# A change to a kernel

A Trainium2 kernel in raw Bass. Each change is traced through the code before it is run; then its result is given, and at the end why.

## The inputs

From the reference program:

~~~python
kernel_name = 'mk_xattn_ffn_d1_seqx_r4_b57ee9'
~~~

The reference program's inputs, by name, type and shape:

~~~text
x: float32 [32, 256, 256]
ctx_1024: float32 [32, 256, 256]
fside_Bx1xSxS2_0: float32 [32, 1, 256, 256]
L0_xattn_Wq: float32 [1024, 256]
L0_xattn_Wk: float32 [1024, 256]
L0_xattn_Wv: float32 [1024, 256]
L0_xattn_Wo: float32 [256, 1024]
L0_ffn_input_ids: int32 [2, 128]
L0_ffn_gate_w: float32 [16, 256]
L0_ffn_gate_b: float32 [16]
L0_ffn_w13: float32 [16, 256, 256]
L0_ffn_w2: float32 [16, 256, 128]
L0_ffn_w13_s: float32 [256, 256]
L0_ffn_w2_s: float32 [256, 128]
~~~

## The kernel

This version passes the check below. Parts that the changes do not touch are left out, as marked.

~~~python
from contextlib import ExitStack
import concourse.bass as bass
from concourse import mybir
F32 = mybir.dt.float32
F32R = mybir.dt.float32r
U32 = mybir.dt.uint32
I32 = mybir.dt.int32
BF16 = mybir.dt.bfloat16
ALU = mybir.AluOpType
ACT = mybir.ActivationFunctionType
AXX = mybir.AxisListType.X
P = 128
EPS = 1e-5
TOPK = 4
ROUTE_SCALE = 2.5
BIG = 3.0e38
DMA = 16
# ... lines 18 to 20 left out
BATCH_TOKENS = 256
# ... lines 22 to 24 left out
GROUP_START = [sum(GROUP_BATCHES[:g]) for g in range(GROUPS + 1)]
EARLY = GROUP_START[-1] - 1
SET_BATCHES = 2
SET_TILES = SET_BATCHES * BATCH_TILES
SETS = GROUP_START[-1] // SET_BATCHES
GROUP_SETS = [n // SET_BATCHES for n in GROUP_BATCHES]
FIRST_SET = [start // SET_BATCHES for start in GROUP_START]
# ... lines 32 to 35 left out
def units_filled(s):
    rows = (s - FIRST_SET[group_of(s)] + 1) * SET_BATCHES * BATCH_TOKENS * TOPK
    return ((rows + N_EXPERTS * (P - 1)) // P + 1) // 2
PAIRS_OF = [units_filled(FIRST_SET[g + 1] - 1) for g in range(GROUPS)]
TABLE_COLUMNS = [-(-2 * pairs // P) for pairs in PAIRS_OF]
# ... lines 41 to 45 left out
class Chain:
    def __init__(self, sem):
        self.sem, self.count = sem, 0
# ... lines 49 to 51 left out
    def here(self, eng):
        if self.count:
            eng.wait_ge(self.sem, self.count)
class Ring:
    def __init__(self, make_tensor, make_sem, name, size, shape, dt):
        self.tiles = [make_tensor(f"{name}{i}", shape, dt) for i in range(size)]
        self.sems = [make_sem(f"s_{name}{i}") for i in range(size)]
        self.size = size
    def tile(self, n):
        return self.tiles[n % self.size]
    def sem(self, n):
        return self.sems[n % self.size]
    def wait(self, eng, n):
        eng.wait_ge(self.sem(n), DMA * (n // self.size + 1))
def f32(ap):
    return ap.bitcast(F32)
def split_products(eng, out, left, right, first=True, last=True):
    eng.matmul(out, left[0], right[0], start=first, stop=False)
    eng.matmul(out, left[0], right[1], start=False, stop=False)
    return eng.matmul(out, left[1], right[0], start=False, stop=last)
class Shared:
    def __init__(self, ctx, nc, B, S, D, n_exp):
        def sb(name, shape, dt=F32):
            return ctx.enter_context(nc.sbuf_tensor(name, shape, dt))
        def sem(name):
            return ctx.enter_context(nc.semaphore(name))
        self.ident = sb("ident", [P, P])
# ... lines 79 to 85 stand in the diff
        self.tri, self.ones = sb("tri", [P, P], BF16), sb("ones", [P, P], BF16)
        self.tile_at = sb("tile_at", [P, max(TABLE_COLUMNS)])
        self.warm = sb("warm", [P, 1])
        self.s_tri, self.s_warm = sem("s_tri"), sem("s_warm")
        self.s_scat = [[sem(f"s_scat{g}_{i}") for i in range(2)] for g in range(GROUPS)]
        self.s_xnout = [sem(f"s_xnout{i}") for i in range(2)]
        self.s_ident, self.s_gate = sem("s_ident"), sem("s_gate")
        wv_at = -(-nc.sbuf_base // 32) * 32
        self.wv = [sb("wv" + part, [P, D // P, ATTENTION_WIDTH], F32R) for part in ("_hi", "_lo")]
        at = -(-nc.sbuf_base // 32) * 32
# ... lines 96 to 98 left out
        self.blocks = [nc.alloc_sbuf_tensor_at(f"block{n}", [P, TOPK * D], F32, offset=at + n * block)[:, :]
                       for n in range(len(self.wqk) * D // P * ATTENTION_WIDTH // (TOPK * D))]
# ... lines 101 to 104 left out
        self.raw += [(block[:, 0:D // P * h1], block[:, D // P * h1:D // P * h1 + D]) for block in self.blocks]
        self.x_third = [nc.alloc_sbuf_tensor_at(f"x_third{n}", [P, D // P, S], F32R, offset=wv_at + 4 * ((2 * n + 1) * ATTENTION_WIDTH + 512))
                        for n in range(2)]
        self.gate_third = nc.alloc_sbuf_tensor_at("gate_third", [P, S // P, EXPERT_WIDTH], F32, offset=wv_at + 4 * (512 + D))
# ... lines 109 to 115 stand in the diff
                            for g in range(GROUPS)]
        self.xn_rows = nc.dram_tensor("xn_rows", [EARLY, S, D], F32, kind="Internal").ap()
        self.router = Router(ctx, nc, self)
# ... lines 119 to 134 left out
    def scattered_here(self, eng, b):
        g = sum(b >= start for start in GROUP_START[1:GROUPS])
        turns = (b - GROUP_START[g]) // 2 + 1
        eng.wait_ge(self.s_scat[g][b % 2], BATCH_TILES * TOPK * DMA * turns)
class Router:
    LEAD = N_EXPERTS // 2
    def __init__(self, ctx, nc, shared):
        def sb(what, shape, dt=F32):
            return ctx.enter_context(nc.sbuf_tensor("r_" + what, shape, dt))
        def sem(what):
            return ctx.enter_context(nc.semaphore("r_" + what))
        self.shared = shared
# ... lines 147 to 161 left out
        self.gap, self.kept = sb("gap", [P, N_EXPERTS]), sb("kept", [P, N_EXPERTS])
# ... lines 163 to 167 left out
        self.s_weight, self.s_ended, self.s_slot = sem("weight"), sem("ended"), sem("slot")
        self.chain = Chain(sem("chain"))
        self.placing = Chain(sem("placing"))
# ... lines 171 to 179 left out
    def choose(self, dve, s, k):
# ... lines 181 to 192 left out
        elif k in (3, 4):
# ... lines 194 to 196 left out
        elif k in (5, 6):
# ... lines 198 to 202 left out
        elif k == 8:
            if s >= 2:
                dve.wait_ge(self.s_slot, s - 1)
# ... lines 206 to 243 left out
    PLACE_STEPS = 23
    def place(self, eng, chain, s, k):
        opens = s in FIRST_SET
        rank, count = self.pos[s % 2][:, 0:SET_TILES, :], self.pos[s % 2][:, SET_TILES, :]
        ends, room, following = self.ends[:, s, :], self.room[:, :], self.following[:, :]
        fresh, gap, kept, within = self.fresh[:, :], self.gap[:, :], self.kept[:, :], self.within[:, :, :]
# ... lines 250 to 300 left out
        elif k in (14, 15, 16):
# ... lines 302 to 319 left out
    def tabulate(self, dve, g):
# ... lines 321 to 323 left out
        count, turn, back = (a[:, :] for a in self.passed)
        dve.wait_ge(self.s_slot, FIRST_SET[g + 1])
        for q in range(TABLE_COLUMNS[g]):
# ... lines 327 to 335 left out
            at = sum(TABLE_COLUMNS[:g]) + q
# ... lines 337 to 341 left out
    shared.attention_operands = operands
def emit_attention(nc, shared, block, ident_dram, gate_wT, gate_b, iota, x, ctxT, mask, wqT, wkT, wvT, woT, x2, w13_sT, w2_sT, w13T, w2T):
    B, S, D = x.shape
# ... lines 345 to 347 left out
    NT = S // P
# ... lines 349 to 361 left out
    router = shared.router
# ... lines 363 to 378 left out
    scatter_at, step = {}, 0
# ... lines 380 to 386 left out
    scattered = 1 + max(b for b, t, j in scatter_at.values())
    reload_at = {step - 8: b for step, (b, t, j) in scatter_at.items() if t + j == 0}
    shared.scattered_before = scattered
# ... lines 390 to 395 left out
    with ExitStack() as ctx:
        def sb(name, shape, dt=F32):
            return ctx.enter_context(nc.sbuf_tensor(name, shape, dt))
        def sem(name):
            return ctx.enter_context(nc.semaphore(name))
# ... lines 401 to 418 left out
        def later_weights(g):
            return range(HALF + 2 * g, HALF + 2 * g + 2) if g < LATER_STEPS else ()
# ... lines 421 to 427 stand in the diff
        assert len(s_x2out) == x_in.size
        xn = shared.rows.tile(2)
# ... lines 430 to 458 left out
        sv = Ring(sb, sem, "sv", 2, [P, NT, D], F32)
# ... lines 460 to 466 left out
        s_bn2, s_agg2, s_veps2, s_rstd2, s_xn2 = (sem(n) for n in ("s_bn2", "s_agg2", "s_veps2", "s_rstd2", "s_xn2"))
# ... lines 468 to 477 left out
        s_pj, s_hi, s_pjfree = sem("s_pj"), sem("s_hi"), sem("s_pjfree")
        s_S, s_T, s_PV = sem("s_S"), sem("s_T"), sem("s_PV")
        s_max, s_exp, s_rinv, s_norm = sem("s_max"), sem("s_exp"), sem("s_rinv"), sem("s_norm")
# ... lines 481 to 483 left out
        uses, number = {}, {}
        def use(step, what):
# ... lines 486 to 528 left out
        assert len(V_STEPS) == 2 * NT == len(WO_STEPS)
        def qk_buf(pair):
            return pair % QK_RING
        def half(a):
            return slice(a * DH, (a + 1) * DH)
        def stacked_here(eng, pair, a):
            eng.wait_ge(s_qkst[pair % 2][a], 2 * DMA * (pair // 2 + 1))
        shared.finished = [(s_pj, len(number)), (shared.s_warm, 1), (router.s_weight, SETS - 1), (s_attlo, G // 2)]
        @block.sync
        def _(sp):
            def load_x(n):
                if n < B:
                    if n >= x_in.size:
                        sp.wait_ge(s_x2out[n % x_in.size], DMA * (n // x_in.size))
                        sp.wait_ge(s_xn2, NT * (min(n - x_in.size, EARLY - 1) + 1))
                    sp.dma_start(x_in.tile(n)[:, :, :], x[n].rearrange("(p t) d -> p t d", p=P)).then_inc(x_in.sem(n), DMA)
            def load_context(n):
                if n < B:
                    if n >= c_in.size:
                        sp.wait_ge(s_clo, n - c_in.size + 1)
                    elif n:
                        sp.wait_ge(s_wlo, ways.index(c_in.tile(n)) + 1)
                    sp.dma_start(c_in.tile(n)[:, :, :], ctxT[n].rearrange("(p k) s -> p k s", p=P)).then_inc(c_in.sem(n), DMA)
            def load_mask(n):
                if n < B:
                    if n >= 2:
                        sp.wait_ge(s_max, H * (n - 1))
                    elif n:
                        sp.wait_ge(s_wlo, ways.index(m_in.tile(n)) + 1)
# ... lines 558 to 566 left out
            def stack(pair):
                src, to = qk_sp[qk_buf(pair)], qk_st[pair % 2]
                sp.wait_ge(s_pjfree, number[("q", pair)] + 1)
# ... lines 570 to 577 left out
            def store(b):
                sp.wait_ge(s_pjfree, number[("wo", b, WO_LAST)] + 1)
                sp.dma_start(x2[b].rearrange("(p t) d -> p t d", p=P), x_in.tile(b)[:, :, :]).then_inc(
# ... lines 581 to 589 left out
            def store_normed(b):
                sp.wait_ge(s_xn2, NT * (b + 1))
                sp.dma_start(shared.xn_rows[b].rearrange("(p t) d -> p t d", p=P), xn2[b % 2][:, :, :]).then_inc(
                    shared.s_xnout[b % 2], DMA)
            def load_normed(b):
                sp.wait_ge(shared.s_xnout[b % 2], DMA * (b // 2 + 1))
                if b >= sv.size:
                    shared.scattered_here(sp, b - sv.size)
                sp.dma_start(sv.tile(b)[:, :, :], shared.xn_rows[b].rearrange("(p t) d -> p t d", p=P)).then_inc(sv.sem(b), DMA)
            load_x(0)
            load_context(0)
            sp.dma_start(ident[:, :], ident_dram).then_inc(shared.s_ident, DMA)
# ... lines 602 to 608 left out
            sp.wait_ge(s_wlo, ways.index(x_in.tile(1)) + 1)
# ... lines 610 to 612 left out
            sp.dma_start(shared.gate[:, :, :], gate_wT.rearrange("(k p) e -> p k e", p=P)).then_inc(shared.s_gate, DMA)
            sp.dma_start(shared.gate_b[:, :], gate_b.partition_broadcast(P)).then_inc(shared.s_gate, DMA)
            sp.dma_start(shared.iota[:, :], iota).then_inc(shared.s_gate, DMA)
            for g in steps:
# ... lines 617 to 627 left out
                if h == XN_OUT_STEP and 0 <= b - 2 < EARLY:
# ... lines 629 to 631 left out
                if g == SHARED_STEP - 6:
                    sp.wait_ge(s_clo, B)
                    for m, source in ((0, w13_sT.rearrange("(k p) n -> p k n", p=P)), (1, w2_sT)):
# ... lines 635 to 641 stand in the diff
                        shared.load_weights(sp, n, w13T, w2T)
                if 0 <= g - WEIGHTS_STEP < 4:
                    sp.wait_ge(s_pj, number[("q", B * NP - 1)] + 1)
# ... lines 645 to 653 left out
        def _(pool):
# ... lines 655 to 667 left out
            pool.wait_ge(router.s_lead, router.LEADS)
            def split_context(b):
                if b >= 2:
                    pool.wait_ge(s_pj, max(number[("k", b * NP - NP - 1)], number[("v", b - 2, 2 * NT - 1)]) + 1)
# ... lines 672 to 691 left out
            def apply_norm2(b, t):
                if t == 0:
                    pool.wait_ge(s_rstd2, b + 1)
                    if b >= 2:
                        pool.wait_ge(shared.s_xnout[b % 2], DMA * (b // 2))
                        pool.wait_ge(s_pj, number[("rT", b - 2)] + 1)
                pool.tensor_scalar(xn2[b % 2][:, t, :], x_in.tile(b)[:, t, :], mv2[:, t, 0:1], rstd2[:, t:t + 1],
                                   ALU.subtract, ALU.mult).then_inc(s_xn2, 1)
            def scatter(b, t, j):
                g = sum(b >= start for start in GROUP_START[1:GROUPS])
                if t + j == 0:
                    if b % SET_BATCHES == 0:
                        pool.wait_ge(router.s_slot, b // SET_BATCHES + 1)
# ... lines 705 to 712 left out
            for g in range(G):
# ... lines 714 to 727 left out
                last.then_inc(s_norm, 1)
# ... lines 729 to 738 left out
                for s, k in place_at.get(g, ()):
                    if k == 0:
                        pool.wait_ge(s_pjfree, number[("rk", s)] + 1)
# ... lines 742 to 747 left out
        def _(pe):
# ... lines 749 to 818 left out
            def scores(g):
# ... lines 820 to 824 left out
                for t in range(NT):
                    at = slice(t * P, (t + 1) * P)
# ... lines 827 to 838 left out
            def values(g):
                pair, a = divmod(g, 2)
                b, j = divmod(pair, NP)
                pe.wait_ge(s_ptlo, g + 1)
                if a == 0 and j % (NP // 2) == 0:
                    pe.wait_ge(s_pjfree, number[("v", b, NT - 1 if j == 0 else 2 * NT - 1)] + 1)
                if g >= 2:
                    pe.wait_ge(s_sum, g - 1)
                for k in range(NT):
                    for part in range(2):
                        last = pe.matmul(pV[g % 2][:, 0:S], V[:, k, j, 2 * a:2 * a + 2, :],
                                         PT[g % PT_RING][part][:, k, :], start=k + part == 0, stop=k == NT - 1 and part == 1)
                last.then_inc(s_PV, 1)
# ... lines 852 to 956 left out
        def _(dve):
# ... lines 958 to 984 left out
            def lo_part(what):
                kind, n = what[0], what[1]
                ps = pj[number[what] % 2]
                if kind == "lg":
                    dve.wait_ge(s_pj, number[what] + 1)
                    turn, at = divmod(n, SET_BATCHES)
# ... lines 991 to 1033 left out
                last.then_inc(s_pjfree, 1)
            def inverse_sums(g):
                r = g % E_RING
                dve.wait_ge(s_exp, g + 1)
                if g >= E_RING:
                    dve.wait_ge(s_norm, g - E_RING + 1)
# ... lines 1040 to 1050 left out
            for g in steps:
                b, h = divmod(g, H)
                if 0 <= g < G:
                    r = g % E_RING
                    dve.wait_ge(s_S, g + 1)
                    if g < E_RING:
                        dve.wait_ge(s_wlo, ways.index(E[g]) + 1)
                    if h == 0:
                        m_in.wait(dve, b)
                    if g >= E_RING:
                        dve.wait_ge(s_T, g - E_RING + 1)
# ... lines 1062 to 1107 left out
                if g == SHARED_STEP + 1:
                    dve.wait_ge(shared.s_swhi, 1)
                    for at, source in ((slice(0, 2 * EXPERT_WIDTH), c_in.tiles[0]), (slice(2 * EXPERT_WIDTH, None), shared.gate)):
                        dve.tensor_tensor(shared.sw13[1][:, :, at], source[:, :, :], f32(shared.sw13[0][:, :, at]), ALU.subtract)
                    dve.tensor_tensor(shared.sw2[1], c_in.tiles[1][:, 0, :], f32(shared.sw2[0]), ALU.subtract).then_inc(shared.s_swlo, 1)
# ... lines 1113 to 1123 left out
def emit_experts(nc, shared, block, x2, w13T, w2T, out):
    B, S, D = x2.shape
    N_EXP = w13T.shape[0]
    INTER = w2T.shape[1]
    NT, NK = S // P, D // P
    H1 = 2 * INTER
# ... lines 1130 to 1141 stand in the diff
            units.append(("sorted", g, k))
            while len(waiting) > ENDING and first_c[g] + k + 1 >= sorted_before(waiting[0] // SET_BATCHES) + 4 * (waiting[0] % SET_BATCHES) + 2:
                units.append(("dense", waiting.pop(0)))
    units += [("dense", b) for b in waiting]
    units.insert(LATE_AT, ("dense", LAST))
    assert count_of("dense", units) == B
    U = len(units)
    at_dense = {u[1]: i for i, u in enumerate(units) if u[0] == "dense"}
    at_sorted = {first_c[u[1]] + u[2]: i for i, u in enumerate(units) if u[0] == "sorted"}
# ... lines 1151 to 1167 stand in the diff
            scatter_at.setdefault(at + n * BATCH_STEPS // (NT * TOPK), []).append((b, n // TOPK, n % TOPK))
        at += BATCH_STEPS
    COMBINE = 4
    TILE_STEPS, LAST_STEPS, LANDED = 2.0, 1.2, 7
# ... lines 1172 to 1179 stand in the diff
        from_step = start + take
    gather_at = {}
    for n, step in enumerate(gather_of):
        gather_at.setdefault(step, []).append(n)
    PARK, SUM = "park", "sum"
    uses = []
    for b in range(B):
        i, first, last = at_dense[b], gather_of[b * NT], gather_of[b * NT + 1]
        if b in PARKED:
            uses.append((i + 3, i + 6, PARK, b))
            uses.append((first + 1, last + COMBINE + 2, SUM, b))
        else:
            uses.append((min(i + 3, first + 1), max(i + 6, last + COMBINE + 2), SUM, b))
    uses.sort()
    use_of = {u[2:]: n for n, u in enumerate(uses)}
    joins = {b: b not in PARKED for b in range(B)}
    loads_at, stores_at = {}, {}
    for n, (load, store, kind, b) in enumerate(uses):
# ... lines 1198 to 1212 stand in the diff
    def is_last(i):
        return is_a("dense", i) and units[i][1] == LAST
    def works(i):
        return 0 <= i < U and units[i][0] != "none"
    def worked(i):
        return sum(u[0] != "none" for u in units[:max(i, 0)])
    def sorted_number(i):
        return first_c[units[i][1]] + units[i][2]
# ... lines 1221 to 1224 left out
    with ExitStack() as ctx:
        def sb(name, shape, dt=F32):
            return ctx.enter_context(nc.sbuf_tensor(name, shape, dt))
        def sem(name):
            return ctx.enter_context(nc.semaphore(name))
        def pair_of(name, shape):
            return sb(name + "_hi", shape, F32R), sb(name + "_lo", shape, F32R)
        sorted_rows = shared.sorted_rows
        expert_rows = [nc.dram_tensor(f"expert_rows{g}", [2 * PAIRS_OF[g] * P, D], F32, kind="Internal").ap()
                       for g in range(GROUPS)]
        w13 = pair_of("w13", [P, N_EXP, NK, H1])
# ... lines 1236 to 1258 stand in the diff
        xT = [pair_of(f"exT{n}", [P, NK, S]) for n in range(2)] + [shared.x_third]
        gate_act = [sb(f"gate_act{n}", [P, NT, INTER]) for n in range(2)] + [shared.gate_third]
        NXT, NGA = len(xT), len(gate_act)
        hT = [pair_of(f"ehT{n}", [P, NT, P]) for n in range(2)] + [shared.hidden_third]
        NHT = len(hT)
        NYS = 3
        YS_BLOCK = 4
# ... lines 1266 to 1276 stand in the diff
        expert_of = sb("expert_of", [1, 2 * first_c[-1]], I32)
        pT = [ctx.enter_context(nc.psum_tensor(f"epT{n}", [P, NK, S], F32)) for n in range(2)]
        pG = [ctx.enter_context(nc.psum_tensor(f"epG{n}", [P, NT, H1], F32)) for n in range(2)]
# ... lines 1280 to 1284 left out
        s_norm = sem("e_norm")
        VARIANCE, INVERSE, SHIFT, NORMED = 1, 2, 3, 4
        s_T, s_xhi, s_xlo = sem("e_T"), sem("e_xhi"), sem("e_xlo")
# ... lines 1288 to 1290 left out
        s_rank, s_placed = sem("e_rank"), sem("e_placed")
# ... lines 1292 to 1299 left out
        def activated_free(eng, i):
# ... lines 1301 to 1303 left out
            elif earlier:
                eng.wait_ge(s_hlo, worked(earlier[-1]) + 1)
            elif worked(i) == NGA - 1:
                eng.wait_ge(s_w2lo, 1)
        def hidden_here(eng, i):
            if is_sorted(i):
                eng.wait_ge(s_hT, turned(i) + 1)
            else:
                eng.wait_ge(s_hid, worked(i) + 1)
# ... lines 1313 to 1316 left out
        def gate_part(i):
            return pG[worked(i) % 2][:, :, 0:INTER] if is_sorted(i) else pG[worked(i) % 2][:, 0, :].rearrange("p (t q) -> p t q", t=NT)
        def up_part(i):
            return pG[worked(i) % 2][:, :, INTER:H1] if is_sorted(i) else pG[worked(i) % 2][:, 1, :].rearrange("p (t q) -> p t q", t=NT)
        def split13(e, part):
            return w13[part][:, e, :, :]
        def split2(e, part):
            return w2[part][:, e, :]
# ... lines 1325 to 1331 stand in the diff
            for n in range(2):
                shared.scattered_here(eng, scattered - 1 - n)
                shared.cleared_here(eng, SETS - 1 - n)
        @block.sync
        def _(sp):
            def load_weights(e, held):
                sp.wait_ge(s_w13lo, held + 1)
                sp.wait_ge(s_w2lo, held + 1)
                shared.load_weights(sp, e, w13T, w2T)
# ... lines 1341 to 1365 stand in the diff
            def store_acc(use):
                kind, b = uses[use][2:]
# ... lines 1368 to 1371 left out
                sp.dma_start(rows_of(out[b] if kind == SUM else x2[b]), acc[acc_of[use]][:, :, :]).then_inc(s_accout[acc_of[use]], DMA)
            def load_sorted(i):
                g, k = units[i][1:]
                c = sorted_number(i)
                if k == 0:
# ... lines 1377 to 1384 stand in the diff
            def store_sorted(i):
                g, k = units[i][1:]
# ... lines 1387 to 1389 left out
                sp.dma_start(rows_of(expert_rows[g][(k - 1) * S:(k + 1) * S, :]), ys[q % NYS][:, :, :]).then_inc(s_yst[q % NYS], DMA)
            def load_to_scatter(b):
# ... lines 1392 to 1397 stand in the diff
                sp.wait_ge(router.s_ended, g + 1)
                for q in range(TABLE_COLUMNS[g]):
                    n, at = min(P, 2 * PAIRS_OF[g] - q * P), 2 * first_c[g] + q * P
                    column = sum(TABLE_COLUMNS[:g]) + q
# ... lines 1402 to 1408 stand in the diff
                    spread_experts(0)
                for e, held in again_at.get(i, ()):
                    load_weights(e, held)
                if i == TABLE_AT + 1:
                    spread_experts(1)
                if is_a("sorted", i + 6) and sorted_number(i + 6) % 2 == 0:
                    load_sorted(i + 6)
                if is_a("sorted", i - 5) and sorted_number(i - 5) % 2:
                    store_sorted(i - 5)
                for b in fetch_at.get(i, ()):
                    load_to_scatter(b)
                for use in stores_at.get(i, ()):
                    store_acc(use)
# ... lines 1422 to 1428 stand in the diff
            pool.memset(mhalf[:, :], -0.5).then_inc(s_const, 1)
            pool.wait_ge(s_const, 1)
            def inverse_std():
                pool.wait_ge(s_norm, VARIANCE)
                pool.tensor_tensor(rstd[:, :], veps[:, :], mhalf[:, :], ALU.pow).then_inc(s_norm, 1)
# ... lines 1434 to 1438 left out
            def keep_pace(i):
                if worked(i - 4):
                    pool.wait_ge(s_y, worked(i - 4))
            def scatter(b, t, j):
                g = sum(b >= start for start in GROUP_START[1:GROUPS])
                n = b - scattered
                if t + j == 0:
                    if b % SET_BATCHES == 0:
                        pool.wait_ge(router.s_slot, b // SET_BATCHES + 1)
                        shared.cleared_here(pool, b // SET_BATCHES)
                    if b == LAST:
                        pool.wait_ge(s_norm, NORMED)
                    else:
                        pool.wait_ge(s_toscat[n % 2], DMA * (n // 2 + 1))
                rows = xn_last if b == LAST else to_scatter[n % 2]
                pool.indirect_dma_start(
                    out=sorted_rows[g], out_offset=bass.IndirectOffsetOnAxis(ap=shared.slot[:, b * NT + t, j:j + 1], axis=0),
                    in_=rows[:, t, :], in_offset=None).then_inc(shared.s_scat[g][b % 2], DMA)
            def gather(n, j):
                s = n // SET_TILES
                g = group_of(s)
                if j == 0:
                    if n % SET_TILES == 0:
                        for r in range(NYS):
                            stored = [q for q in range(sorted_before(s) // 2) if q % NYS == r]
                            pool.wait_ge(s_yst[r], DMA * len(stored))
                    if n == 0:
                        pool.wait_ge(s_w13lo, N_EXP)
                        pool.wait_ge(s_w2lo, N_EXP)
                    if n >= NCB:
                        pool.wait_ge(s_cadd, n - NCB + 1)
                pool.indirect_dma_start(
# ... lines 1471 to 1480 stand in the diff
                    scatter(b, t, j)
                for n, j in gathers_at.get(i, ()):
                    gather(n, j)
        @block.tensor
        def _(pe):
            def transposed(i):
                u = units[i]
                if is_last(i):
                    pe.wait_ge(s_norm, NORMED)
                    rows = xn_last
                elif u[0] == "dense":
                    m = before_last.index(u[1])
                    pe.wait_ge(s_xln[m % NLN], DMA * (m // NLN + 1))
                    rows = x_ln[m % NLN]
                else:
                    c = sorted_number(i)
                    q = c // 2
                    pe.wait_ge(s_xg[q % NXG], DMA * (q // NXG + 1))
                    rows = xg[q % NXG][:, quad_tiles(c), :]
                w = worked(i)
                if w >= 2:
                    pe.wait_ge(s_xlo, w - 1)
                for t in range(NT):
                    for k in range(NK):
                        last = pe.transpose(pT[w % 2][:, k, t * P:(t + 1) * P], rows[:, t, k * P:(k + 1) * P], shared.ident[:, :])
                last.then_inc(s_T, 1)
            experts = {}
            def gate_up(i):
                u, w = units[i], worked(i)
# ... lines 1510 to 1512 left out
                if u[0] == "dense":
                    if i == 0:
                        pe.wait_ge(shared.s_swlo, 1)
# ... lines 1516 to 1519 left out
                    if is_last(i):
                        pe.wait_ge(s_placed, 1)
# ... lines 1522 to 1526 left out
                else:
# ... lines 1528 to 1532 left out
                    if k2 % 2 == 0:
                        _, values = nc.values_load_multi_w_load_instructions(
# ... lines 1535 to 1544 left out
            def hidden_T(i):
# ... lines 1546 to 1548 left out
                if earlier:
                    pe.wait_ge(s_hlo, worked(earlier[-1]) + 1)
                elif hidden_at(i) is pR:
                    pe.wait_ge(s_placed, 2)
# ... lines 1553 to 1574 left out
            for i in STEPS:
# ... lines 1576 to 1583 left out
                for s, at in LATE_RANKS.items():
                    if i == at:
                        router.ranks(pe, s, pR).then_inc(s_rank, 1)
        @block.scalar
        def _(act):
            ATTENTION_INPUT_FROM = 6
            def weight_hi(e):
                shared.weights_here(act, e)
                if e == ATTENTION_INPUT_FROM:
                    for n in range(4):
                        act.wait_ge(shared.s_rows_out[n], DMA * (B // 4))
                a = shared.raw_weights(e)[0]
                act.activation(split13(e, 0), a, ACT.Copy).then_inc(s_whi, 1)
            def x_hi(i):
                w = worked(i)
                act.wait_ge(s_T, w + 1)
# ... lines 1600 to 1609 left out
            def keep_logits(i):
                w = worked(i)
                act.wait_ge(s_GU, w + 1)
                act.activation(router.sc[SET % 2][:, NT:2 * NT, :], pR[:, 0:NT * N_EXP].rearrange("p (t e) -> p t e", t=NT), ACT.Copy).then_inc(s_lg, 1)
# ... lines 1614 to 1655 left out
        def _(dve):
# ... lines 1657 to 1664 left out
            def statistics():
                dve.wait_ge(s_xlast, DMA)
# ... lines 1667 to 1672 left out
                dve.tensor_scalar(veps[:, :], mv[:, :, 1], EPS, None, ALU.add).then_inc(s_norm, 1)
            def shift():
                dve.wait_ge(s_norm, INVERSE)
                dve.scalar_tensor_tensor(nmr[:, :], mv[:, :, 0], -1.0, rstd[:, :], ALU.mult, ALU.mult).then_inc(s_norm, 1)
# ... lines 1677 to 1693 left out
            def add_shared(i):
                b = units[i][1]
                use = dense_use(b)
# ... lines 1697 to 1701 left out
            def combine(n, part):
                b, t = divmod(n, NT)
                use = use_of[SUM, b]
# ... lines 1705 to 1713 left out
                dve.wait_ge(s_cg[n % NCB], TOPK * DMA * (n // NCB + 1))
                if joins[b] and at_dense[b] + 5 <= gather_of[n] + COMBINE:
                    dve.wait_ge(s_yde, turn_of[b] + 1)
                if t == 0:
                    acc_here(dve, use)
                    dve.wait_ge(router.s_weight, b // SET_BATCHES + 1)
# ... lines 1720 to 1727 left out
            for i in STEPS:
# ... lines 1729 to 1739 left out
                for n in gather_at.get(i - COMBINE, ()):
                    combine(n, 0)
                for e in weights_at.get(i, ()):
                    weight_lo(e)
                if works(i):
# ... lines 1745 to 1751 stand in the diff
                        router.choose(dve, SET, k)
                for turn, (s, at) in enumerate(LATE_RANKS.items()):
                    if i == at:
# ... lines 1755 to 1762 stand in the diff
                    router.tabulate(dve, 1)
                for n in gather_at.get(i - COMBINE, ()):
                    combine(n, 1)
def program(nc, ins, out):
    B, S, D = ins["x"].shape
    n_exp = ins["gate_wT"].shape[1]
    x2 = nc.dram_tensor("x_plus_attention", [B, S, D], F32, kind="Internal").ap()
    comb = nc.dram_tensor("combination_weights", [B, n_exp, S], F32, kind="Internal").ap()
    with ExitStack() as ctx:
        shared = Shared(ctx, nc, B, S, D, n_exp)
# ... lines 1773 to 1775 left out
def kernel(**inputs):
# ... lines 1777 to 1794 left out
    ins = {n: nc.dram_tensor(f"in_{n}", a.shape, mybir.dt.from_np(a.dtype), kind="ExternalInput").ap()
# ... lines 1796 to 1800 left out
~~~

## The check

Each version is built for the chip and then run in the instruction-level simulator with its race detector on. The run must end, and the outputs must be finite and agree with the reference within bounds. A version can fail by a data race, a semaphore race, a deadlock, NaN or inf, wrong values, a read of memory that it has not written, or a refusal by the build. The simulator fills memory that was never written with NaN and refuses most reads of bytes that still belong to an earlier tile.

## Change 1, to the kernel above

~~~diff
--- before.py
+++ after.py
@@ -79,7 +79,7 @@
         self.gate = sb("gate", [P, D // P, n_exp])
         self.gate_b = sb("gate_b", [P, n_exp])
         self.iota = sb("iota", [P, n_exp])
-        self.rows = Ring(sb, sem, "rows", 3, [P, S // P, D], F32)
+        self.rows = Ring(sb, sem, "rows", 5, [P, S // P, D], F32)
         self.slot = sb("slot", [P, B * S // P, TOPK], U32)
         self.weight = sb("weight", [P, B * S // P, TOPK])
         self.ended = sb("ended", [P, sum(TABLE_COLUMNS)], I32)
@@ -109,7 +109,8 @@
         self.sw13 = [w[:, :, 0:2 * EXPERT_WIDTH + n_exp] for w in self.wv]
         self.hidden_third = [w[:, :, 288:288 + P] for w in self.wv]
         self.sw2 = [w[:, 0, 512:512 + D] for w in self.wv]
-        self.s_first_rows, self.s_sw, self.s_swhi, self.s_swlo = (sem(n) for n in ("s_first_rows", "s_sw", "s_swhi", "s_swlo"))
+        self.s_sw, self.s_swhi, self.s_swlo = (sem(n) for n in ("s_sw", "s_swhi", "s_swlo"))
+        self.s_first_rows = [sem(f"s_first_rows{n}") for n in range(3)]
         self.s_rows_out = [sem(f"s_rows_out{i}") for i in range(4)]
         self.s_zero = [sem(f"s_zero{n}") for n in range(2)]
         self.sorted_rows = [nc.dram_tensor(f"sorted_rows{g}", [2 * PAIRS_OF[g] * P, D], F32, kind="Internal").ap()
@@ -421,7 +422,9 @@
         def wo_weight(g):
             return W_V + g - WO_FROM if 0 <= g - WO_FROM < W_O - W_V else None
         ident = shared.ident
-        x_in = Ring(sb, sem, "x_in", 4, [P, NT, D], F32)
+        def x_tile(name, shape, dt):
+            return {"x_in0": shared.rows.tile(3), "x_in1": shared.rows.tile(4)}.get(name) or sb(name, shape, dt)
+        x_in = Ring(x_tile, sem, "x_in", 4, [P, NT, D], F32)
         c_in = Ring(sb, sem, "c_in", 2, [P, NK, S], F32)
         m_in = Ring(sb, sem, "m_in", 2, [P, NT, S], F32)
         s_x2out = shared.s_rows_out
@@ -533,6 +536,7 @@
             return slice(a * DH, (a + 1) * DH)
         def stacked_here(eng, pair, a):
             eng.wait_ge(s_qkst[pair % 2][a], 2 * DMA * (pair // 2 + 1))
+        shared.banks_read = [(s_pjfree, max(n for n in number.values() if n % 2 == i) + 1) for i in range(2)]
         shared.finished = [(s_pj, len(number)), (shared.s_warm, 1), (router.s_weight, SETS - 1), (s_attlo, G // 2)]
         @block.sync
         def _(sp):
@@ -635,7 +639,13 @@
                         to = c_in.tiles[m][:, 0, :] if m else c_in.tiles[m][:, :, :]
                         sp.dma_start(to, source).then_inc(shared.s_sw, DMA)
                     sp.wait_ge(s_pj, number[("xT", B - 1)] + 1)
-                    sp.dma_start(xn[:, :, :], shared.xn_rows[0].rearrange("(p t) d -> p t d", p=P)).then_inc(shared.s_first_rows, DMA)
+                    sp.dma_start(xn[:, :, :], shared.xn_rows[0].rearrange("(p t) d -> p t d", p=P)).then_inc(shared.s_first_rows[0], DMA)
+                    for n in range(2):
+                        kept = B - x_in.size + n
+                        sp.wait_ge(s_x2out[n], DMA * (kept // x_in.size + 1))
+                        sp.wait_ge(s_xn2, NT * (kept + 1))
+                        sp.dma_start(x_in.tile(n)[:, :, :], shared.xn_rows[n + 1].rearrange("(p t) d -> p t d", p=P)).then_inc(
+                            shared.s_first_rows[n + 1], DMA)
                 if g == WEIGHTS_STEP - 4:
                     sp.wait_ge(s_pj, number[("v", B - 1, 2 * NT - 1)] + 1)
                     for n in range(2):
@@ -1130,12 +1140,12 @@
     LAST = B - 1
     router = shared.router
     assert B == GROUP_START[-1] and N_EXP == N_EXPERTS and S == BATCH_TOKENS and EARLY == LAST
-    PARKED, LATE_AT = [0, 1, 2, LAST], 5
+    PARKED, LATE_AT = [0, 1, 2, LAST], 8
     units = [("dense", b) for b in PARKED if b != LAST]
     first_c = [sum(PAIRS_OF[:g]) for g in range(GROUPS + 1)]
     def sorted_before(s):
         return first_c[group_of(s)] + units_filled(s)
-    ENDING = 5
+    ENDING = 10
     waiting = [b for b in range(B) if b not in PARKED]
     for g in range(GROUPS):
         for k in range(PAIRS_OF[g]):
@@ -1151,17 +1161,19 @@
     in_turn = [u[1] for u in units if u[0] == "dense"]
     turn_of = {b: m for m, b in enumerate(in_turn)}
     before_last = [b for b in in_turn if b != LAST]
-    CHOOSE_AT = LATE_AT + 1
+    SPLIT_STEPS = 12
+    CHOOSE_AT = SPLIT_STEPS - 1
     LATE_RANKS = {SETS - 2: 0, SETS - 1: CHOOSE_AT + 9}
-    LATE_PLACES = 4
+    LATE_PLACES, POOL_PLACES = 3, 2
     LATE_STEPS = -(-router.PLACE_STEPS // LATE_PLACES)
+    POOL_STEPS = -(-router.PLACE_STEPS // POOL_PLACES)
     TABLE_AT = LATE_RANKS[SETS - 1] + LATE_STEPS + 1
     scattered = shared.scattered_before
     BATCH_STEPS, SCATTER_FROM = 4, 10
     scatter_at, fetch_at, at = {}, {}, SCATTER_FROM
     for b in range(scattered, B):
         if b // SET_BATCHES in LATE_RANKS:
-            at = max(at, LATE_RANKS[b // SET_BATCHES] + LATE_STEPS + 2)
+            at = max(at, LATE_RANKS[b // SET_BATCHES] + (LATE_STEPS if b // SET_BATCHES == SETS - 1 else POOL_STEPS) + 2)
         if b != LAST:
             fetch_at.setdefault(at - 3, []).append(b)
         for n in range(NT * TOPK):
@@ -1172,8 +1184,8 @@
     gather_of, gathers_at, from_step = [], {}, float(at)
     for n in range(B * NT):
         s = n // SET_TILES
-        take = LAST_STEPS if s == SETS - 1 else TILE_STEPS
         start = max(from_step, at_sorted[sorted_before(s) - 1] + LANDED)
+        take = LAST_STEPS if start >= U else TILE_STEPS
         gather_of.append(int(start))
         for j in range(TOPK):
             gathers_at.setdefault(int(start + j * take / TOPK), []).append((n, j))
@@ -1198,15 +1210,16 @@
         loads_at.setdefault(load, []).append(n)
         stores_at.setdefault(store, []).append(n)
     assert all(pairs % 2 == 0 for pairs in PAIRS_OF)
-    NACC = 7
+    NACC, LATER, IN_BLOCKS = 12, 3, 4
+    LATER_FROM = max(scatter_at) + 3
     STEPS = range(-6, max(stores_at) + 1)
     weights_at = {}
     for e in range(N_EXP):
-        weights_at.setdefault(e * 10 // N_EXP - 1, []).append(e)
+        weights_at.setdefault(e * SPLIT_STEPS // N_EXP - 1, []).append(e)
     again_at = {}
     for e in range(len(shared.raw), N_EXP):
         held = shared.raw_slot(e)
-        again_at.setdefault(held * 10 // N_EXP, []).append((e, held))
+        again_at.setdefault(held * SPLIT_STEPS // N_EXP, []).append((e, held))
     SET = SETS - 1
     def is_a(kind, i):
         return 0 <= i < U and units[i][0] == kind
@@ -1236,23 +1249,27 @@
         w2 = pair_of("w2", [P, N_EXP, D])
         assert H1 == 2 * EXPERT_WIDTH
         sw13, sw2 = shared.sw13, shared.sw2
-        x_ln = [shared.rows.tile(2), sb("x_ln3", [P, NT, D])] + [shared.rows.tile(n) for n in range(2)]
+        x_ln = [shared.rows.tile(n) for n in (2, 3, 4, 0)]
         NLN = len(x_ln)
-        s_xln = [shared.s_first_rows] + [sem(f"e_xln{n}") for n in range(1, NLN)]
+        READY = len(shared.s_first_rows)
+        s_xln = shared.s_first_rows + [sem(f"e_xln{n}") for n in range(READY, NLN)]
         xn_last = sb("xn_last", [P, NT, D])
         s_xlast = sem("e_xlast")
         s_toscat = [sem(f"e_toscat{n}") for n in range(2)]
         acc_of, acc_turn = [], []
-        free_at = {n: n - NACC - 100 if n >= 2 else -100 for n in range(NACC)}
+        free_at = {n: LATER_FROM if n >= NACC - LATER else SPLIT_STEPS + 1 if n < IN_BLOCKS else n - NACC - 100 for n in range(NACC)}
         for load, store, kind, b in uses:
             n = min((n for n in range(NACC) if free_at[n] <= load), key=lambda n: free_at[n])
             acc_turn.append(acc_of.count(n))
             acc_of.append(n)
             free_at[n] = store
         blocks = shared.blocks
-        acc = [blocks[7][:, n * NT * D:(n + 1) * NT * D].rearrange("p (t d) -> p t d", d=D) for n in range(2)]
-        acc += [sb(f"acc{n}", [P, NT, D]) for n in range(2, NACC)]
-        s_accin, s_accout = [sem(f"e_accin{n}") for n in range(NACC)], [sem(f"e_accout{n}") for n in range(NACC)]
+        acc = [blocks[7 - n // 2 * 4][:, n % 2 * NT * D:(n % 2 + 1) * NT * D].rearrange("p (t d) -> p t d", d=D) for n in range(IN_BLOCKS)]
+        KEPT_ROWS = NACC - LATER - 1
+        acc += [sb(f"acc{n}", [P, NT, D]) for n in range(IN_BLOCKS, KEPT_ROWS)] + [shared.rows.tile(1)]
+        OWN = NACC - LATER - 2
+        s_accin, s_accout = [sem(f"e_accin{n}") for n in range(OWN)], [sem(f"e_accout{n}") for n in range(OWN)]
+        s_accin[2:2], s_accout[2:2] = [shared.s_gate, shared.s_sw], [shared.s_rows_out[LATER], shared.s_ident]
         NXG = 3
         xg = [sb(f"xg{n}", [P, QUAD_TILES, D]) for n in range(NXG)]
         s_xg = [sem(f"e_xg{n}") for n in range(NXG)]
@@ -1266,11 +1283,18 @@
         raw_in = {n: max(e for e in range(N_EXP) if shared.raw_slot(e) == len(shared.wv) + n) for n in range(len(blocks))}
         ys = [blocks[YS_BLOCK + n].rearrange("p (t d) -> p t d", d=D) for n in range(NYS)]
         s_yst = [sem(f"e_yst{n}") for n in range(NYS)]
-        NCB = 4
+        NCB = 3
         cbuf = [blocks[n].rearrange("p (j d) -> p j d", d=D) for n in range(NCB)]
         s_cg = [sem(f"e_cg{n}") for n in range(NCB)]
-        x_last = xg[NXG - 1][:, 0:NT, :]
         to_scatter = [sb(f"to_scatter{n}", [P, NT, D]) for n in range(2)]
+        x_last = to_scatter[1]
+        acc += [xn_last] + to_scatter
+        s_accin += [s_xlast] + s_toscat
+        s_accout += shared.s_rows_out[0:LATER]
+        stored = DMA * B // len(shared.s_rows_out)
+        loaded_before = [0, 0, 3 * DMA, 2 * DMA] + [0] * (OWN - 2) + [DMA] + [DMA * len(range(scattered + n, LAST, 2)) for n in range(2)]
+        stored_before = [0, 0, stored, DMA] + [0] * (OWN - 2) + [stored] * LATER
+        assert len(acc) == NACC and LATER_FROM > LATE_AT
         st6, mv = sb("est", [P, NT, 6]), sb("emv", [P, NT, 2])
         veps, rstd, nmr = (sb(f"e{what}", [P, NT]) for what in ("veps", "rstd", "nmr"))
         mhalf = sb("emhalf", [P, NT])
@@ -1325,7 +1349,8 @@
         def dense_use(b):
             return use_of[PARK if b in PARKED else SUM, b]
         def acc_here(eng, use):
-            eng.wait_ge(s_accin[acc_of[use]], DMA * (acc_turn[use] + 1))
+            n = acc_of[use]
+            eng.wait_ge(s_accin[n], loaded_before[n] + DMA * (acc_turn[use] + 1))
         def attention_done(eng):
             for what, count in shared.finished:
                 eng.wait_ge(what, count)
@@ -1341,25 +1366,32 @@
             def load_last():
                 sp.wait_ge(shared.s_rows_out[LAST % 4], DMA * (LAST // 4 + 1))
                 sp.dma_start(x_last[:, :, :], rows_of(x2[LAST])).then_inc(s_xlast, DMA)
+            def xn_stored(b):
+                sp.wait_ge(shared.s_xnout[b % 2], DMA * (b // 2 + 1))
             def load_dense(b):
                 m = before_last.index(b)
                 if m >= NLN:
                     sp.wait_ge(s_T, worked(at_dense[before_last[m - NLN]]) + 1)
-                if m in (2, 3):
-                    kept = EARLY - 1 - (EARLY - 1 - m) % 2
-                    sp.wait_ge(shared.s_xnout[m % 2], DMA * (kept // 2 + 1))
+                if m == READY:
+                    xn_stored(EARLY - 1 - (EARLY - 1) % 2)
                 sp.wait_ge(shared.s_xnout[b % 2], DMA * (b // 2 + 1))
                 sp.dma_start(x_ln[m % NLN][:, :, :], rows_of(shared.xn_rows[b])).then_inc(s_xln[m % NLN], DMA)
             def load_acc(use):
                 kind, b = uses[use][2:]
-                if acc_of[use] < 2 and acc_turn[use] == 0:
+                if acc_of[use] < IN_BLOCKS and acc_turn[use] == 0:
                     sp.wait_ge(s_w13lo, N_EXP)
                     sp.wait_ge(s_w2lo, N_EXP)
+                if acc_of[use] >= NACC - LATER and acc_turn[use] == 0:
+                    for b2 in (LAST - 1, LAST):
+                        shared.scattered_here(sp, b2)
+                    sp.wait_ge(s_T, worked(at_dense[LAST]) + 1)
+                if acc_of[use] == KEPT_ROWS and acc_turn[use] == 0:
+                    xn_stored(EARLY - 1 - EARLY % 2)
                 if acc_turn[use]:
-                    sp.wait_ge(s_accout[acc_of[use]], DMA * acc_turn[use])
+                    sp.wait_ge(s_accout[acc_of[use]], stored_before[acc_of[use]] + DMA * acc_turn[use])
                 summed = use_of.get((PARK, b)) if kind == SUM else None
                 if summed is not None:
-                    sp.wait_ge(s_accout[acc_of[summed]], DMA * (acc_turn[summed] + 1))
+                    sp.wait_ge(s_accout[acc_of[summed]], stored_before[acc_of[summed]] + DMA * (acc_turn[summed] + 1))
                 else:
                     sp.wait_ge(shared.s_rows_out[b % 4], DMA * (b // 4 + 1))
                 sp.dma_start(acc[acc_of[use]][:, :, :], rows_of(x2[b])).then_inc(s_accin[acc_of[use]], DMA)
@@ -1377,8 +1409,6 @@
                     for b in (GROUP_START[g + 1] - 2, GROUP_START[g + 1] - 1):
                         shared.scattered_here(sp, b)
                 q = c // 2
-                if q == NXG - 1:
-                    sp.wait_ge(s_norm, NORMED)
                 if q >= NXG:
                     sp.wait_ge(s_T, worked(at_sorted[2 * (q - NXG) + 1]) + 1)
                 sp.dma_start(xg[q % NXG][:, :, :], rows_of(sorted_rows[g][k * S:(k + 2) * S, :])).then_inc(s_xg[q % NXG], DMA)
@@ -1392,6 +1422,8 @@
                 n = b - scattered
                 if n >= 2:
                     shared.scattered_here(sp, b - 2)
+                elif n == 1:
+                    sp.wait_ge(s_norm, NORMED)
                 sp.wait_ge(shared.s_xnout[b % 2], DMA * (b // 2 + 1))
                 sp.dma_start(to_scatter[n % 2][:, :, :], rows_of(shared.xn_rows[b])).then_inc(s_toscat[n % 2], DMA)
             def spread_experts(g):
@@ -1402,7 +1434,7 @@
                     sp.dma_start(expert_of[0:1, at:at + n], shared.ended[0:n, column:column + 1]).then_inc(s_et[g], DMA)
             attention_done(sp)
             for i in STEPS:
-                if is_a("dense", i + 5) and not is_last(i + 5) and i + 5:
+                if is_a("dense", i + 5) and not is_last(i + 5) and before_last.index(units[i + 5][1]) >= READY:
                     load_dense(units[i + 5][1])
                 if i == -2:
                     load_last()
@@ -1422,7 +1454,7 @@
                 for use in loads_at.get(i, ()):
                     load_acc(use)
             for n in range(NACC):
-                sp.wait_ge(s_accout[n], DMA * acc_of.count(n))
+                sp.wait_ge(s_accout[n], stored_before[n] + DMA * acc_of.count(n))
         @block.gpsimd
         def _(pool):
             attention_done(pool)
@@ -1471,10 +1503,16 @@
                     out=cbuf[n % NCB][:, j, :], out_offset=None, in_=expert_rows[g][0:units_filled(s) * S, :],
                     in_offset=bass.IndirectOffsetOnAxis(ap=shared.slot[:, n, j:j + 1], axis=0)).then_inc(s_cg[n % NCB], DMA)
             for i in STEPS:
-                if i == LATE_AT - 4:
+                if i == LATE_AT - 6:
                     inverse_std()
                 for e in weights_at.get(i, ()):
                     split_second(e)
+                at = i - LATE_RANKS[SETS - 2] - 1
+                if 0 <= at < POOL_STEPS:
+                    if at == 0:
+                        pool.wait_ge(s_placed, 1)
+                    for k in range(POOL_PLACES * at, min(POOL_PLACES * (at + 1), router.PLACE_STEPS)):
+                        router.place(pool, router.placing, SETS - 2, k)
                 if i in scatter_at or i in gathers_at:
                     keep_pace(i)
                 for b, t, j in scatter_at.get(i, ()):
@@ -1500,6 +1538,8 @@
                 w = worked(i)
                 if w >= 2:
                     pe.wait_ge(s_xlo, w - 1)
+                else:
+                    pe.wait_ge(*shared.banks_read[w])
                 for t in range(NT):
                     for k in range(NK):
                         last = pe.transpose(pT[w % 2][:, k, t * P:(t + 1) * P], rows[:, t, k * P:(k + 1) * P], shared.ident[:, :])
@@ -1745,7 +1785,7 @@
                     hidden(i)
                 if works(i - 2):
                     hidden_lo(i - 2)
-                if is_last(i + 5):
+                if is_last(i + 7):
                     statistics()
                 if 0 <= i - CHOOSE_AT < (router.SET_STEPS + 1) // 2:
                     for k in range(2 * (i - CHOOSE_AT), min(2 * (i - CHOOSE_AT) + 2, router.SET_STEPS)):
@@ -1755,8 +1795,9 @@
                         dve.wait_ge(s_rank, turn + 1)
                         router.keep_ranks(dve, s, pR).then_inc(s_placed, 1)
                         dve.wait_ge(s_placed, turn + 1)
-                        dve.wait_ge(router.s_slot, s)
-                    if 0 < i - at <= LATE_STEPS:
+                        if s == SETS - 1:
+                            dve.wait_ge(router.s_slot, s)
+                    if s == SETS - 1 and 0 < i - at <= LATE_STEPS:
                         for k in range(LATE_PLACES * (i - at - 1), min(LATE_PLACES * (i - at), router.PLACE_STEPS)):
                             router.place(dve, router.chain, s, k)
                 if i == TABLE_AT:
~~~

### Trace

1. Hunks in order.
- `rows` ring grows from 3 to 5 tiles; `s_first_rows` becomes three semaphores.
- `x_in0` and `x_in1` become `shared.rows.tile(3)` and `tile(4)`.
- `banks_read`: an `s_pjfree` count per `pj` parity.
- SP loads `xn_rows[1]`, `xn_rows[2]` into `x_in.tile(0)`, `tile(1)` at the end of attention.
- `LATE_AT` 8, `ENDING` 10, `SPLIT_STEPS` 12, `CHOOSE_AT` 11, `LATE_PLACES` 3, `POOL_PLACES` 2, the scatter start, `take`.
- `NACC` 12, `LATER` 3, `IN_BLOCKS` 4, `LATER_FROM`; weight steps over 12.
- `x_ln` is rows tiles 2, 3, 4, 0; `acc` is rebuilt from blocks 7 and 3, four own tiles, rows tile 1, `xn_last`, `to_scatter`; semaphores are borrowed with bases `loaded_before` and `stored_before`.
- `NCB` 3; `x_last = to_scatter[1]`.
- Waits altered in `acc_here`, `load_dense`, `load_acc`, `load_sorted`, `load_to_scatter` and the final drain.
- Pool places set `SETS - 2`; `inverse_std` and `statistics` move; the first two expert transposes wait on `banks_read`.

2. Build. `{...}.get(name) or sb(...)` tests the truth of a tensor handle; the Trainium skill does not say how a handle evaluates. `OWN` = 12 - 3 - 2 = 7; two inserts give 9, three appends give 12 for both semaphore lists. `acc`: 4 + 4 (`range(4, 8)`) + 1 + 3 = 12, meeting the assert. `loaded_before`: 4 + 5 + 1 + 2 = 12; `stored_before`: 4 + 5 + 3 = 12. Semaphores: two more `s_first_rows`, two more in the `rows` ring, `e_xln` 3 to 1, `e_acc` 14 to 14, `e_cg` 4 to 3, net one more. Attention space: two shared tiles added, two `x_in` dropped. Expert space: two shared tiles added, `x_ln3` and one own `acc` dropped. No growth in space.

3. Blocks. `blocks[7 - n // 2 * 4]` gives 7, 7, 3, 3. With `NCB` 3, `cbuf` uses blocks 0 to 2 and `ys` blocks 4 to 6, so block 3 is free. It holds raw weights first; `acc_of[use] < IN_BLOCKS` waits on `s_w13lo` and `s_w2lo` at `N_EXP`. Weight steps are `e * 12 // N_EXP - 1`, at most 10, and `free_at` is 13, so the wait can be met.

4. Borrowed load semaphores. `s_gate` receives three printed DMAs, 48 = `3 * DMA`. `s_sw`: the printed loop has m = 0, 1, giving 32. The step 1108 code reads `shared.gate` as part of `sw13`, loaded under `s_gate`, so no third `s_sw` load is printed. `s_xlast` base 16 matches `load_last`. `s_toscat[n]` base counts `range(scattered + n, LAST, 2)`, the batches fetched with `n % 2`, LAST excluded. Counts agree.

5. Are the new increments ordered after the old waits? `s_xlast` waiter is DVE `statistics`; the new load follows `s_T` for LAST, which follows `NORMED`. `s_toscat` waiters are Pool scatters, covered by `scattered_here(sp, LAST - 1)` and `LAST`. `s_ident` waiters are the transposes long before. `s_gate` and `s_sw` waiters precede `s_swlo` and the weight split. `s_rows_out[k]` base is `16 * B / 4`. Later waits `DMA * (b // 4 + 1)` never exceed that base. A new increment could satisfy them early only if an attention store were still in flight: slots 9 to 11 are stored behind DVE's `s_cadd`, which follows ACT's waits in `weight_hi(6)` on all four `s_rows_out`, and slot 2 uses `s_rows_out[3]`, which `load_last` waits to `DMA * (LAST // 4 + 1)` at i = -2 when B is a multiple of 4. ACT's waits in `weight_hi(6)` precede `s_w13lo` at `N_EXP`, which SP waits on before slot 2 loads. Closed.

6. Prefetch into `x_in.tile(0)`, `tile(1)`. With B = 16 as an example, `kept` = 12, 13; `s_x2out[n] >= 16 * 4` covers the store of that batch, and `s_xn2 >= NT * (kept + 1)` covers Pool's `apply_norm2` read, the same pair `load_x` uses. Both batches are below `EARLY` = 15, so the counts are reachable in total. Two questions remain. First, is the store of batch B - 3 issued on SP before step `SHARED_STEP - 6`? If not, SP waits on itself. That step already waits `s_pj` for `("xT", B - 1)`; the store step and `SHARED_STEP` are left out. Second, are `xn_rows[1]`, `[2]` written? `load_normed` waits `s_xnout` on SP for each batch reloaded, which covers them if batches 1 and 2 were reloaded earlier; `reload_at` timing is partly left out.

7. `x_ln` order. `before_last` starts 0, 1, 2; m = 0, 1, 2 read tiles 2, 3, 4 under `s_first_rows[m]` at 16, matching the prefetched batches. `load_dense` starts at m >= 3. m = 3 writes tile 0 after `xn_stored(14)` (B = 16: 14 - 0), waiting `s_xnout[0]` at 16 * 8, as the old code did for m = 2. m = 4 writes tile 2 after `s_T` for m = 0 and raises `s_first_rows[0]` to 32, which `DMA * (m // NLN + 1)` expects. m = 7 raises `e_xln3` to 32. Slot 8 is tile 1, after `xn_stored(13)`: 14 - 15 % 2 = 13, the last odd batch. Consistent.

8. `x_last = to_scatter[1]`. `load_last` writes it at i = -2; `n == 1` waits `NORMED` before the fetch overwrites it. `n >= 2` waits on batch b - 2. The removed wait in `load_sorted` guarded `xg[2]`, which no longer holds `x_last`. Slots 10 and 11 wait for LAST - 1 and LAST scattered; the `s_scat` parity counts include LAST - 2. Slot 9, `xn_last`, is read by the LAST scatter and the transpose, both waited on. `LATER_FROM` lies after the last scatter step, so no self-wait arises from `scattered_here`.

9. Norm chain. `statistics` at i = 1, `inverse_std` at i = 2 on Pool, the transpose of unit 8 later. The steps for `shift` and the normalising write are left out; `s_norm` counts order them. Pool at i = 2 waits on DVE at i = 1, which precedes it in step order.

10. Pool placing. At i = 1 Pool waits `s_placed >= 1`, raised by DVE at i = 0 after `keep_ranks`; 12 steps cover 23 places, i = 1 to 12. Attention already places on Pool with `place_at`, and Pool's own order puts set `SETS - 3` before this, so the dropped DVE wait on `s_slot` is replaced by queue order plus the chain. DVE at i = 20 waits `s_slot >= SETS - 1` before touching `room`, `gap`, `kept`. `choose` for set `SETS - 1` runs from i = 11, overlapping the last Pool places at i = 11, 12; `k == 8` waits `s_slot >= s - 1` only. Whether `choose` writes scratch that `place` reads, or whether `place` waits on something raised later, lies in left-out lines. The parity indices `pos[s % 2]` separate the sets. Scatters of set `SETS - 2` start at i >= 14.

11. `banks_read`. This only adds waits on `s_pjfree` counts that attention reaches, if every numbered use increments it. The largest, `len(number)`, matches the `s_pj` total in `finished`. Its presence in a version with earlier rows guards the `pT` banks against DVE's last `pj` reads.

12. Weighing. Every borrowed semaphore base matches the printed increments, and every reused tile has a wait on its last reader. No fault follows from the printed lines. The riskiest new access is the prefetch into `x_in.tile(n)`, closed by `sp.wait_ge(s_x2out[n], ...)` and `sp.wait_ge(s_xn2, NT * (kept + 1))`, with the source rows and the SP ordering resting on left-out lines; next is Pool placing beside `choose`. The forecast is a pass, with a race or deadlock as the main risk.

Verdict before the run: it passes the check (chance of passing: 60 in 100).

### Result

The version passed the check. It also gave the right result on a Trainium2 chip.

## Why change 1 passed

A near version failed with a data race:

~~~text
PsumBankConflict: PSUM bank conflict (core 0): PE WRITE(epT1) and the earlier DVE READ(pj1) both use PSUM bank 1, partitions 0-31, and nothing orders them: the earlier instruction is DVE instruction #5151 and engine PE is only synchronized with DVE instructions through #5150.
Prior Instruction I-40924 : DVE TensorTensor wait:S[s_pjfree]>=887 out=[dt.float32@x_in3_set+256:[[512, 128], [1, 256]]] in=[dt.float32@pj1_set:[[512, 128], [1, 256]], dt.float32@x_in3_set+256:[[512, 128], [1, 256]]] op=AluOpType.add  update:S[s_pjfree]++1
[cut]
~~~

From that version to this one:

~~~diff
--- before.py
+++ after.py
@@ -537,4 +537,5 @@
         def stacked_here(eng, pair, a):
             eng.wait_ge(s_qkst[pair % 2][a], 2 * DMA * (pair // 2 + 1))
+        shared.banks_read = [(s_pjfree, max(n for n in number.values() if n % 2 == i) + 1) for i in range(2)]
         shared.finished = [(s_pj, len(number)), (shared.s_warm, 1), (router.s_weight, SETS - 1), (s_attlo, G // 2)]
         @block.sync
@@ -1267,5 +1268,7 @@
         KEPT_ROWS = NACC - LATER - 1
         acc += [sb(f"acc{n}", [P, NT, D]) for n in range(IN_BLOCKS, KEPT_ROWS)] + [shared.rows.tile(1)]
-        s_accin, s_accout = [sem(f"e_accin{n}") for n in range(NACC - LATER)], [sem(f"e_accout{n}") for n in range(NACC - LATER)]
+        OWN = NACC - LATER - 2
+        s_accin, s_accout = [sem(f"e_accin{n}") for n in range(OWN)], [sem(f"e_accout{n}") for n in range(OWN)]
+        s_accin[2:2], s_accout[2:2] = [shared.s_gate, shared.s_sw], [shared.s_rows_out[LATER], shared.s_ident]
         NXG = 3
         xg = [sb(f"xg{n}", [P, QUAD_TILES, D]) for n in range(NXG)]
@@ -1289,6 +1292,7 @@
         s_accin += [s_xlast] + s_toscat
         s_accout += shared.s_rows_out[0:LATER]
-        loaded_before = [0] * (NACC - LATER) + [DMA] + [DMA * len(range(scattered + n, LAST, 2)) for n in range(2)]
-        stored_before = [0] * (NACC - LATER) + [DMA * B // len(shared.s_rows_out)] * LATER
+        stored = DMA * B // len(shared.s_rows_out)
+        loaded_before = [0, 0, 3 * DMA, 2 * DMA] + [0] * (OWN - 2) + [DMA] + [DMA * len(range(scattered + n, LAST, 2)) for n in range(2)]
+        stored_before = [0, 0, stored, DMA] + [0] * (OWN - 2) + [stored] * LATER
         assert len(acc) == NACC and LATER_FROM > LATE_AT
         st6, mv = sb("est", [P, NT, 6]), sb("emv", [P, NT, 2])
@@ -1535,4 +1539,6 @@
                 if w >= 2:
                     pe.wait_ge(s_xlo, w - 1)
+                else:
+                    pe.wait_ge(*shared.banks_read[w])
                 for t in range(NT):
                     for k in range(NK):
~~~

The riskiest place was the first expert transposes. The change prefetches `xn_rows[1]` and `xn_rows[2]` during attention, so, without the new `else` branch, the printed `transposed(i)` for `w` = 1 waits only on `s_first_rows[1]`, as `w` = 0 already waited only on its prefetched rows. In the passing kernel, unit 1's rows came through `load_dense` after `attention_done(sp)` and after SP's attention stores, which wait on `s_pjfree` (`shared.finished` does not); that likely held PE back.

The rule comes from the Trainium skill, "PSUM — Partial Sum Buffer": two engines on one bank and quadrant at once raise `PSUM_COLLISION`, so the bank needs a semaphore guard. The message shows `epT1` and `pj1` sharing bank 1.

The near version lacked `else: pe.wait_ge(*shared.banks_read[w])`; its other differing lines only change which semaphores and base counts two `acc` slots use. Its PE write of `epT1`, which is `pT[w % 2]` with `w` = 1, was synchronized through DVE #5150 only. DVE #5151 (I-40924) read `pj1`, added into `x_in3`, and incremented `s_pjfree` after waiting for 887.

`banks_read[1]` is the largest odd `number` plus 1. `lo_part` reads `pj[number[what] % 2]`, so that count includes the last `pj1` read. I-40924 is use 891, the last one, and raises the count to 892, the awaited value. `banks_read[0]` is the same wait for the even uses. The message reports no conflict on `epT0`, the kernel above passed without that wait, and its removal alone was not run. The chip run gave the right result.

The trace in hindsight. The forecast was right. Step 11 named the deciding line and its purpose, guarding the `pT` banks against DVE's last `pj` reads, but inferred this from the line's presence and step 12 ranked the prefetch higher. Step 4's "The step 1108 code" mislabels the `g == SHARED_STEP + 1` block; its counts, 48 and 32, hold. Steps 6 and 7 took B = 16 as an example, and step 5 assumed B is a multiple of 4. Steps 6, 9 and 10 rested on left-out lines, and step 2 left the handle's truth test open. The pass settles the build, the SP self-wait, the `xn_rows` source order and Pool placing beside `choose`.

To carry over. When a load is moved ahead of a phase-end wait, check whether the next phase's first TensorE write into a new PSUM tensor relied on that wait. If nothing else orders it, it needs a wait that covers the last VectorE or ScalarE access to the earlier tensor in the same bank.
